# Reworked tail of the DLRM tower: three MLP batches, the last pair split over both copy engines and spare PSUM, and the last spread shared by three engines

A Trainium2 kernel in raw Bass, reviewed for correctness before it was run.

## The reference

~~~python
import numpy as np
import jax
import jax.numpy as jnp
def _softmax(x, axis=-1):
    return jax.nn.softmax(x, axis=axis)
def _gelu(x):
    return jax.nn.gelu(x, approximate=True)
def _silu(x):
    return jax.nn.silu(x)
def _sigmoid(x):
    return jax.nn.sigmoid(x)
def _layernorm(x, axis=-1, eps=1e-05):
    m = jnp.mean(x, axis=axis, keepdims=True)
    v = jnp.var(x, axis=axis, keepdims=True)
    return (x - m) / jnp.sqrt(v + eps)
def _scatter_add(tgt, idx, src, axis=0):
    return tgt.at[idx].add(src)
def _segment_sum(src, seg, n):
    return jax.ops.segment_sum(src, seg, n)
kernel_name = 'mk_dlrm_tower_d1_rec_r8_1dcc26'
def setup_inputs(seed: int=0):
    np.random.seed(seed)
    _w = jnp.asarray
    def _rec_inputs():
        import jax
        import jax.numpy as jnp
        _tk = jax.random.key(seed)
        dense_ctx = jax.random.normal(jax.random.fold_in(_tk, 190), (512, 16), jnp.float32)
        ids = jnp.stack([jax.random.randint(jax.random.fold_in(_tk, 200 + f), (512,), 0, v, jnp.int32) for f, v in enumerate([12500, 1250, 12500, 1000, 12500, 1250, 1250, 1250, 1250, 12500, 12500, 1250, 1000, 1000, 1250, 1250, 12500, 12500, 1250, 1000, 12500, 1250, 1250, 1250, 1000, 1250, 1250, 1250, 1000, 1000, 1000, 1250])], axis=1)
        tbl_0 = 0.05 * jax.random.normal(jax.random.fold_in(_tk, 500 + 0), (12500, 256), jnp.float32)
        tbl_1 = 0.05 * jax.random.normal(jax.random.fold_in(_tk, 500 + 1), (1250, 256), jnp.float32)
        tbl_2 = 0.05 * jax.random.normal(jax.random.fold_in(_tk, 500 + 2), (12500, 256), jnp.float32)
        tbl_3 = 0.05 * jax.random.normal(jax.random.fold_in(_tk, 500 + 3), (1000, 256), jnp.float32)
        tbl_4 = 0.05 * jax.random.normal(jax.random.fold_in(_tk, 500 + 4), (12500, 256), jnp.float32)
        tbl_5 = 0.05 * jax.random.normal(jax.random.fold_in(_tk, 500 + 5), (1250, 256), jnp.float32)
        tbl_6 = 0.05 * jax.random.normal(jax.random.fold_in(_tk, 500 + 6), (1250, 256), jnp.float32)
        tbl_7 = 0.05 * jax.random.normal(jax.random.fold_in(_tk, 500 + 7), (1250, 256), jnp.float32)
        tbl_8 = 0.05 * jax.random.normal(jax.random.fold_in(_tk, 500 + 8), (1250, 256), jnp.float32)
        tbl_9 = 0.05 * jax.random.normal(jax.random.fold_in(_tk, 500 + 9), (12500, 256), jnp.float32)
        tbl_10 = 0.05 * jax.random.normal(jax.random.fold_in(_tk, 500 + 10), (12500, 256), jnp.float32)
        tbl_11 = 0.05 * jax.random.normal(jax.random.fold_in(_tk, 500 + 11), (1250, 256), jnp.float32)
        tbl_12 = 0.05 * jax.random.normal(jax.random.fold_in(_tk, 500 + 12), (1000, 256), jnp.float32)
        tbl_13 = 0.05 * jax.random.normal(jax.random.fold_in(_tk, 500 + 13), (1000, 256), jnp.float32)
        tbl_14 = 0.05 * jax.random.normal(jax.random.fold_in(_tk, 500 + 14), (1250, 256), jnp.float32)
        tbl_15 = 0.05 * jax.random.normal(jax.random.fold_in(_tk, 500 + 15), (1250, 256), jnp.float32)
        tbl_16 = 0.05 * jax.random.normal(jax.random.fold_in(_tk, 500 + 16), (12500, 256), jnp.float32)
        tbl_17 = 0.05 * jax.random.normal(jax.random.fold_in(_tk, 500 + 17), (12500, 256), jnp.float32)
        tbl_18 = 0.05 * jax.random.normal(jax.random.fold_in(_tk, 500 + 18), (1250, 256), jnp.float32)
        tbl_19 = 0.05 * jax.random.normal(jax.random.fold_in(_tk, 500 + 19), (1000, 256), jnp.float32)
        tbl_20 = 0.05 * jax.random.normal(jax.random.fold_in(_tk, 500 + 20), (12500, 256), jnp.float32)
        tbl_21 = 0.05 * jax.random.normal(jax.random.fold_in(_tk, 500 + 21), (1250, 256), jnp.float32)
        tbl_22 = 0.05 * jax.random.normal(jax.random.fold_in(_tk, 500 + 22), (1250, 256), jnp.float32)
        tbl_23 = 0.05 * jax.random.normal(jax.random.fold_in(_tk, 500 + 23), (1250, 256), jnp.float32)
        tbl_24 = 0.05 * jax.random.normal(jax.random.fold_in(_tk, 500 + 24), (1000, 256), jnp.float32)
        tbl_25 = 0.05 * jax.random.normal(jax.random.fold_in(_tk, 500 + 25), (1250, 256), jnp.float32)
        tbl_26 = 0.05 * jax.random.normal(jax.random.fold_in(_tk, 500 + 26), (1250, 256), jnp.float32)
        tbl_27 = 0.05 * jax.random.normal(jax.random.fold_in(_tk, 500 + 27), (1250, 256), jnp.float32)
        tbl_28 = 0.05 * jax.random.normal(jax.random.fold_in(_tk, 500 + 28), (1000, 256), jnp.float32)
        tbl_29 = 0.05 * jax.random.normal(jax.random.fold_in(_tk, 500 + 29), (1000, 256), jnp.float32)
        tbl_30 = 0.05 * jax.random.normal(jax.random.fold_in(_tk, 500 + 30), (1000, 256), jnp.float32)
        tbl_31 = 0.05 * jax.random.normal(jax.random.fold_in(_tk, 500 + 31), (1250, 256), jnp.float32)
        _rk = jax.random.fold_in(_tk, 7)
        W_top1 = 0.0441942 * jax.random.normal(jax.random.fold_in(_tk, 801), (512, 512), jnp.float32)
        W_top2 = 0.0441942 * jax.random.normal(jax.random.fold_in(_tk, 802), (512, 256), jnp.float32)
        W_top3 = 0.0625 * jax.random.normal(jax.random.fold_in(_tk, 803), (256, 1), jnp.float32)
        b_top1 = jnp.zeros((512,), jnp.float32)
        b_top2 = jnp.zeros((256,), jnp.float32)
        return (dense_ctx, ids, tbl_0, tbl_1, tbl_2, tbl_3, tbl_4, tbl_5, tbl_6, tbl_7, tbl_8, tbl_9, tbl_10, tbl_11, tbl_12, tbl_13, tbl_14, tbl_15, tbl_16, tbl_17, tbl_18, tbl_19, tbl_20, tbl_21, tbl_22, tbl_23, tbl_24, tbl_25, tbl_26, tbl_27, tbl_28, tbl_29, tbl_30, tbl_31, W_top1, b_top1, W_top2, b_top2, W_top3)
    dense_ctx, ids, tbl_0, tbl_1, tbl_2, tbl_3, tbl_4, tbl_5, tbl_6, tbl_7, tbl_8, tbl_9, tbl_10, tbl_11, tbl_12, tbl_13, tbl_14, tbl_15, tbl_16, tbl_17, tbl_18, tbl_19, tbl_20, tbl_21, tbl_22, tbl_23, tbl_24, tbl_25, tbl_26, tbl_27, tbl_28, tbl_29, tbl_30, tbl_31, W_top1, b_top1, W_top2, b_top2, W_top3 = _rec_inputs()
    def _L0_rec_setup():
        import jax, jax.numpy as jnp
        import numpy as np
        B, N, D = (1024, 32, 256)
        key = jax.random.key(seed)
        x = jax.random.normal(key, (B, N, D), dtype=jnp.float32)
        return {'x': x}
    _L0_rec_all = _L0_rec_setup()
    _L0_rec_in = {k: v for k, v in _L0_rec_all.items() if k in ()}
    del _L0_rec_all
    return {'dense_ctx': dense_ctx, 'ids': ids, 'tbl_0': tbl_0, 'tbl_1': tbl_1, 'tbl_2': tbl_2, 'tbl_3': tbl_3, 'tbl_4': tbl_4, 'tbl_5': tbl_5, 'tbl_6': tbl_6, 'tbl_7': tbl_7, 'tbl_8': tbl_8, 'tbl_9': tbl_9, 'tbl_10': tbl_10, 'tbl_11': tbl_11, 'tbl_12': tbl_12, 'tbl_13': tbl_13, 'tbl_14': tbl_14, 'tbl_15': tbl_15, 'tbl_16': tbl_16, 'tbl_17': tbl_17, 'tbl_18': tbl_18, 'tbl_19': tbl_19, 'tbl_20': tbl_20, 'tbl_21': tbl_21, 'tbl_22': tbl_22, 'tbl_23': tbl_23, 'tbl_24': tbl_24, 'tbl_25': tbl_25, 'tbl_26': tbl_26, 'tbl_27': tbl_27, 'tbl_28': tbl_28, 'tbl_29': tbl_29, 'tbl_30': tbl_30, 'tbl_31': tbl_31, 'W_top1': W_top1, 'b_top1': b_top1, 'W_top2': W_top2, 'b_top2': b_top2, 'W_top3': W_top3}
def reference(dense_ctx, ids, tbl_0, tbl_1, tbl_2, tbl_3, tbl_4, tbl_5, tbl_6, tbl_7, tbl_8, tbl_9, tbl_10, tbl_11, tbl_12, tbl_13, tbl_14, tbl_15, tbl_16, tbl_17, tbl_18, tbl_19, tbl_20, tbl_21, tbl_22, tbl_23, tbl_24, tbl_25, tbl_26, tbl_27, tbl_28, tbl_29, tbl_30, tbl_31, W_top1, b_top1, W_top2, b_top2, W_top3):
    import jax
    import jax.numpy as jnp
    def _L0_rec_ref(x):
        import jax, jax.numpy as jnp
        import numpy as np
        B, N, D = (1024, 32, 256)
        b, n, d = x.shape
        iu, ju = jnp.triu_indices(n, k=1)
        dots = jnp.einsum('bnd,bmd->bnm', x, x)
        return dots[:, iu, ju]
    e = jnp.stack([tbl_0[ids[:, 0]], tbl_1[ids[:, 1]], tbl_2[ids[:, 2]], tbl_3[ids[:, 3]], tbl_4[ids[:, 4]], tbl_5[ids[:, 5]], tbl_6[ids[:, 6]], tbl_7[ids[:, 7]], tbl_8[ids[:, 8]], tbl_9[ids[:, 9]], tbl_10[ids[:, 10]], tbl_11[ids[:, 11]], tbl_12[ids[:, 12]], tbl_13[ids[:, 13]], tbl_14[ids[:, 14]], tbl_15[ids[:, 15]], tbl_16[ids[:, 16]], tbl_17[ids[:, 17]], tbl_18[ids[:, 18]], tbl_19[ids[:, 19]], tbl_20[ids[:, 20]], tbl_21[ids[:, 21]], tbl_22[ids[:, 22]], tbl_23[ids[:, 23]], tbl_24[ids[:, 24]], tbl_25[ids[:, 25]], tbl_26[ids[:, 26]], tbl_27[ids[:, 27]], tbl_28[ids[:, 28]], tbl_29[ids[:, 29]], tbl_30[ids[:, 30]], tbl_31[ids[:, 31]]], axis=1)
    z = _L0_rec_ref(e)
    z = z.reshape(z.shape[0], -1)
    h = jnp.concatenate([z, dense_ctx], axis=1)
    h = jnp.maximum(h @ W_top1 + b_top1, 0.0)
    h = jnp.maximum(h @ W_top2 + b_top2, 0.0)
    y = h @ W_top3
    return y
_drawn_inputs = setup_inputs
def setup_inputs(seed=0):
    import zlib
    import numpy as np
    out = dict(_drawn_inputs(seed))
    spreads = {'b_top1': (0.0, 0.1), 'b_top2': (0.0, 0.1)}
    factors = {}
    for name, (base, spread) in spreads.items():
        noise = np.random.default_rng([zlib.crc32(name.encode()), seed]).standard_normal(out[name].shape)
        drawn = base * np.exp(spread * noise) if base else spread * noise
        out[name] = jnp.asarray(drawn.astype(out[name].dtype))
    for name, factor in factors.items():
        out[name] = (out[name] * factor).astype(out[name].dtype)
    return out
~~~

## The kernel before

This version passed the check below.

~~~python
from contextlib import ExitStack
import concourse.bass as bass
import numpy as np
from concourse import mybir
F32 = mybir.dt.float32
I32 = mybir.dt.int32
ALU = mybir.AluOpType
ACT = mybir.ActivationFunctionType
P = 128
B = 512
F = 32
D = 256
KD = D // P
CTX = 16
H1, H2 = 512, 256
KH1, KH2 = H1 // P, H2 // P
J = P // F
TILES = B // J
PAIRS = TILES // 2
UNIT = 8
UNITS = TILES // UNIT
RING = 16
XT_RING = 8
S = F // 2
Q = 4
MM = S // Q
N = 256
WARM = 16
PARTS = [(UNIT * u, UNIT) for u in range(UNITS - 1)] + [(TILES - 8, 4), (TILES - 4, 4)]
LAST_PART = len(PARTS) - 1
BATCHES = [(0, 64, 8), (64, 64, 17)]
LAST = len(BATCHES) - 1
TURN = [(first + tiles) // 2 + 2 for first, tiles, _ in BATCHES]
CELLS = [(j, q) for j in range(J) for q in range(Q)]
DVE_CELLS, ACT_CELLS = CELLS[:9], CELLS[9:]
LANE = np.arange(F)[:, None]
SLOT = np.arange(S)[None, :]
TAKES_UPPER = np.where(LANE < S, LANE >= SLOT, LANE - S < SLOT)
def part_of(tile):
    return next(i for i, (first, tiles) in enumerate(PARTS) if first <= tile < first + tiles)
def ends_part(p):
    return next((i for i, (first, tiles) in enumerate(PARTS) if 2 * p + 2 == first + tiles), None)
def samples(batch):
    first, tiles, _ = BATCHES[batch]
    return slice(first * J, (first + tiles) * J)
def count(batch):
    return BATCHES[batch][1] * J
def dlrm_tower(nc, table, ids, eye, takes_upper, ctx_t, w1z, w1c, b1, w2, b2, w3, y):
    with ExitStack() as stack:
        def sbuf(name, shape, dt=F32):
            return stack.enter_context(nc.sbuf_tensor(name, shape, dt))
        def psum(name, shape):
            return stack.enter_context(nc.psum_tensor(name, shape, F32))
        def sem(name):
            return stack.enter_context(nc.semaphore(name))
        ids_sb = sbuf("ids_sb", [P, B // J + 1], I32)
        row_number = sbuf("row_number", [P, B // J], I32)
        rows = sbuf("rows", [P, RING, D])
        identity = sbuf("identity", [P, P])
        b1_sb = sbuf("b1_sb", [P, KH1])
        b2_sb = sbuf("b2_sb", [P, KH2])
        w3_sb = sbuf("w3_sb", [P, KH2])
        upper_sb = sbuf("upper_sb", [P, UNIT, S], I32)
        xt = sbuf("xt", [P, XT_RING, 2, KD, P])
        slots = sbuf("slots", [P, 2, UNIT, F])
        z = sbuf("z", [P, MM, B])
        ctx_sb = sbuf("ctx_sb", [CTX, B])
        w1c_sb = sbuf("w1c_sb", [CTX, H1])
        w1z_sb = sbuf("w1z_sb", [P, MM, H1])
        w2_sb = sbuf("w2_sb", [P, KH1, H2])
        h1_sb = sbuf("h1_sb", [P, KH1, N])
        h2_sb = sbuf("h2_sb", [P, KH2, N])
        y_sb = sbuf("y_sb", [1, B])
        xt_ps = [psum(f"xt_ps{i}", [P, 2, KD, P]) for i in range(2)]
        gram_ps = [psum(f"gram_ps{i}", [P, UNIT, J, F]) for i in range(2)]
        mlp_ps = [psum(f"mlp_ps{i}", [P, 2, N]) for i in range(2)]
        ids_loaded = sem("ids_loaded")
        identity_loaded = sem("identity_loaded")
        upper_loaded = sem("upper_loaded")
        ctx_loaded = sem("ctx_loaded")
        w1_loaded = sem("w1_loaded")
        b1_loaded = sem("b1_loaded")
        b2_loaded = sem("b2_loaded")
        w3_loaded = sem("w3_loaded")
        w2_loaded = sem("w2_loaded")
        numbered = sem("numbered")
        rows_landed = [sem(f"rows_landed{i}") for i in range(RING)]
        transposed = sem("pairs_transposed")
        xt_ready = [sem("xt_even_ready"), sem("xt_odd_ready")]
        gram_ready = sem("gram_pairs_ready")
        blocks_ready = sem("blocks_ready")
        slots_ready = sem("slots_ready")
        z_dve = sem("z_dve")
        z_act = sem("z_act")
        h1_done = sem("h1_done")
        h1_ready = sem("h1_ready")
        h2_done = sem("h2_done")
        h2_ready = sem("h2_ready")
        y_done = sem("y_done")
        y_ready = sem("y_ready")
        y_stored = sem("y_stored")
        def h1_ps(batch, n):
            if batch == LAST and n < 2:
                return xt_ps[n][:].rearrange("p i k c -> p (i k c)")[:, 0:count(batch)]
            if batch == LAST:
                return gram_ps[n - 2][:, UNIT // 2:UNIT].rearrange("p g j f -> p (g j f)")[:, 0:count(batch)]
            return mlp_ps[n % 2][:, n // 2, 0:count(batch)]
        def h2_ps(batch, n):
            return mlp_ps[n][:, 0, 0:count(batch)]
        def y_ps(batch):
            return mlp_ps[0][0:1, 1, 0:count(batch)]
        block = stack.enter_context(nc.Block())
        @block.sync
        def _(sp):
            sp.dma_start(ids_sb[:], ids).then_inc(ids_loaded, 16)
            sp.dma_start(identity[:], eye).then_inc(identity_loaded, 16)
            sp.wait_ge(transposed, 1)
            sp.dma_start(upper_sb[:], takes_upper).then_inc(upper_loaded, 16)
            sp.dma_start(ctx_sb[:], ctx_t).then_inc(ctx_loaded, 16)
            sp.dma_start(w1c_sb[:], w1c).then_inc(ctx_loaded, 16)
            sp.dma_start(w1z_sb[:], w1z).then_inc(w1_loaded, 16)
            sp.dma_start(b1_sb[:], b1).then_inc(b1_loaded, 16)
            sp.dma_start(w2_sb[:], w2.rearrange("(k p) n -> p k n", p=P)).then_inc(w2_loaded, 16)
            sp.dma_start(b2_sb[:], b2).then_inc(b2_loaded, 16)
            sp.dma_start(w3_sb[:], w3).then_inc(w3_loaded, 16)
            sp.wait_ge(y_ready, LAST + 1)
            sp.dma_start(y.rearrange("b o -> o b"), y_sb[:]).then_inc(y_stored, 16)
            sp.wait_ge(y_stored, 16)
        @block.gpsimd
        def _(pool):
            pool.wait_ge(numbered, 1)
            for n in range(TILES):
                if n >= RING and n % 2 == 0:
                    pool.wait_ge(transposed, (n - RING) // 2 + 1)
                nc.gpsimd.indirect_dma_start(
                    rows[:, n % RING, :], None, table,
                    bass.IndirectOffsetOnAxis(ap=row_number[:, n:n + 1], axis=0),
                ).then_inc(rows_landed[n % RING], 16)
        def copy_pair(engine, copy, p):
            if p >= XT_RING:
                engine.wait_ge(gram_ready, p - XT_RING + 1)
            engine.wait_ge(transposed, p + 1)
            copy(xt[:, p % XT_RING], xt_ps[p % 2][:]).then_inc(xt_ready[p % 2], 1)
        def take_blocks(engine, copy, quadrants, i):
            first, tiles = PARTS[i]
            engine.wait_ge(gram_ready, (first + tiles) // 2)
            if i >= 2:
                engine.wait_ge(z_dve, i - 1)
                engine.wait_ge(z_act, i - 1)
            for j in quadrants:
                last = copy(slots[F * j:F * j + F, i % 2, 0:tiles, :],
                            gram_ps[i % 2][F * j:F * j + F, 0:tiles, j, :])
            last.then_inc(blocks_ready, 1)
        def spread(engine, copy, cells, done, i):
            first, tiles = PARTS[i]
            engine.wait_ge(slots_ready, i + 1)
            to = z[:].rearrange("p m (g j) -> p m g j", j=J)
            for j, q in cells:
                held = slots[F * j:F * j + F, i % 2, 0:tiles, 0:S].rearrange("p g (m q) -> p m g q", q=Q)
                last = copy(to[F * q:F * q + F, :, first:first + tiles, j], held[:, :, :, q])
            last.then_inc(done, 1)
        @block.vector
        def _(dve):
            def take_upper(i):
                _, tiles = PARTS[i]
                dve.wait_ge(upper_loaded, 16)
                dve.wait_ge(blocks_ready, 2 * (i + 1))
                nc.vector.copy_predicated(slots[:, i % 2, 0:tiles, 0:S], upper_sb[:, 0:tiles, :],
                                          slots[:, i % 2, 0:tiles, S:F]).then_inc(slots_ready, 1)
            def relu2(batch, n):
                dve.wait_ge(b2_loaded, 16)
                dve.wait_ge(h2_done, batch * KH2 + (n + 1))
                nc.vector.tensor_scalar(h2_sb[:, n, 0:count(batch)], h2_ps(batch, n), b2_sb[:, n:n + 1], 0.0,
                                        ALU.add, ALU.max).then_inc(h2_ready, 1)
            def keep_y(batch):
                dve.wait_ge(y_done, batch + 1)
                nc.vector.tensor_copy(y_sb[0:1, samples(batch)], y_ps(batch)).then_inc(y_ready, 1)
            def part(i):
                take_blocks(dve, nc.vector.tensor_copy, (0, 1), i)
                take_upper(i)
                spread(dve, nc.vector.tensor_copy, DVE_CELLS, z_dve, i)
            dve.wait_ge(ids_loaded, 16)
            nc.vector.tensor_tensor(row_number[:], ids_sb[:, 0:B // J],
                                    ids_sb[:, B // J:B // J + 1].broadcast_to([P, B // J]), ALU.add).then_inc(numbered, 1)
            for p in range(PAIRS):
                if p % 2 == 0:
                    copy_pair(dve, nc.vector.tensor_copy, p)
                if p and ends_part(p - 1) is not None:
                    part(ends_part(p - 1))
                for batch in range(LAST):
                    if p == TURN[batch] + 1:
                        for n in range(KH2):
                            relu2(batch, n)
                    if p == TURN[batch] + 2:
                        keep_y(batch)
            part(LAST_PART)
            for n in range(KH2):
                relu2(LAST, n)
            keep_y(LAST)
        @block.scalar
        def _(act):
            def relu1(batch):
                act.wait_ge(b1_loaded, 16)
                for n in range(KH1):
                    act.wait_ge(h1_done, batch * KH1 + (n + 1))
                    nc.scalar.activation(h1_sb[:, n, 0:count(batch)], h1_ps(batch, n), ACT.Relu,
                                         bias=b1_sb[:, n:n + 1]).then_inc(h1_ready, 1)
            def part(i):
                take_blocks(act, nc.scalar.copy, (2, 3), i)
                spread(act, nc.scalar.copy, ACT_CELLS, z_act, i)
            for p in range(PAIRS):
                if p and ends_part(p - 1) is not None:
                    part(ends_part(p - 1))
                if p % 2 == 1:
                    copy_pair(act, nc.scalar.copy, p)
                for batch in range(LAST):
                    if p == TURN[batch]:
                        relu1(batch)
            part(LAST_PART)
            relu1(LAST)
        @block.tensor
        def _(pe):
            def transposes(p):
                if p >= 2:
                    pe.wait_ge(xt_ready[p % 2], p // 2)
                for i in range(2):
                    n = 2 * p + i
                    pe.wait_ge(rows_landed[n % RING], 16 * (n // RING + 1))
                    for k in range(KD):
                        last = nc.tensor.transpose(xt_ps[p % 2][:, i, k, :], rows[:, n % RING, k * P:(k + 1) * P],
                                                   identity[:])
                last.then_inc(transposed, 1)
            def gram(p):
                part = part_of(2 * p)
                first, _ = PARTS[part]
                pe.wait_ge(xt_ready[p % 2], p // 2 + 1)
                if 2 * p == first and part >= 2:
                    pe.wait_ge(blocks_ready, 2 * (part - 1))
                for i in range(2):
                    g = 2 * p + i - first
                    for k in range(KD):
                        x = xt[:, p % XT_RING, i, k, :]
                        last = nc.tensor.matmul(gram_ps[part % 2][:, g].rearrange("p j f -> p (j f)"), x, x,
                                                start=(k == 0), stop=(k == KD - 1))
                last.then_inc(gram_ready, 1)
            def context(batch):
                pe.wait_ge(ctx_loaded, 32)
                if batch == LAST:
                    pe.wait_ge(xt_ready[0], PAIRS // 2)
                    pe.wait_ge(xt_ready[1], PAIRS // 2)
                    pe.wait_ge(blocks_ready, 2 * (LAST_PART - 1))
                if batch:
                    pe.wait_ge(y_ready, batch)
                for n in range(KH1):
                    own_bank = batch == LAST or n < 2
                    nc.tensor.matmul(h1_ps(batch, n), w1c_sb[:, n * P:(n + 1) * P],
                                     ctx_sb[:, samples(batch)], start=own_bank, stop=False, skip_group_check=True)
            def z_complete(batch):
                pe.wait_ge(w1_loaded, 16)
                pe.wait_ge(z_dve, BATCHES[batch][2])
                pe.wait_ge(z_act, BATCHES[batch][2])
            def layer1(batch, n):
                for m in range(MM):
                    done = nc.tensor.matmul(h1_ps(batch, n), w1z_sb[:, m, n * P:(n + 1) * P], z[:, m, samples(batch)],
                                            start=False, stop=(m == MM - 1), skip_group_check=True)
                done.then_inc(h1_done, 1)
            def layer2(batch, n, chunks):
                pe.wait_ge(w2_loaded, 16)
                for k in chunks:
                    pe.wait_ge(h1_ready, batch * KH1 + (k + 1))
                    last = nc.tensor.matmul(h2_ps(batch, n), w2_sb[:, k, n * P:(n + 1) * P],
                                            h1_sb[:, k, 0:count(batch)], start=(k == 0), stop=(k == KH1 - 1))
                    if k == KH1 - 1:
                        last.then_inc(h2_done, 1)
            def layer3(batch):
                pe.wait_ge(w3_loaded, 16)
                for k in range(KH2):
                    pe.wait_ge(h2_ready, batch * KH2 + (k + 1))
                    last = nc.tensor.matmul(y_ps(batch), w3_sb[:, k:k + 1], h2_sb[:, k, 0:count(batch)], start=(k == 0),
                                            stop=(k == KH2 - 1))
                last.then_inc(y_done, 1)
            pe.wait_ge(identity_loaded, 16)
            for p in range(PAIRS):
                transposes(p)
                if p:
                    gram(p - 1)
                for batch in range(LAST):
                    if p == TURN[batch]:
                        context(batch)
                        z_complete(batch)
                        for n in range(KH1):
                            if n >= 2:
                                pe.wait_ge(h1_ready, batch * KH1 + (n - 1))
                            layer1(batch, n)
                    if p == TURN[batch] + 1:
                        pe.wait_ge(h1_ready, batch * KH1 + KH1)
                        for n in range(KH2):
                            layer2(batch, n, range(KH1))
                    if p == TURN[batch] + 2:
                        layer3(batch)
            gram(PAIRS - 1)
            context(LAST)
            for _ in range(WARM):
                nc.tensor.transpose(mlp_ps[1][:, 1, 0:P], identity[:], identity[:])
            z_complete(LAST)
            layer1(LAST, 0)
            for k in range(KH1):
                if k + 1 < KH1:
                    layer1(LAST, k + 1)
                for n in range(KH2):
                    layer2(LAST, n, [k])
            layer3(LAST)
def kernel(**inputs):
    import concourse.bacc as bacc
    from concourse.bass_utils import run_bass_kernel_spmd
    tables = [np.asarray(inputs[f"tbl_{f}"]) for f in range(F)]
    first_row = np.concatenate([[0], np.cumsum([t.shape[0] for t in tables])[:-1]]).astype(np.int32)
    w1 = np.asarray(inputs["W_top1"])
    pair_row = np.zeros((F, F), np.int64)
    pair_row[np.triu_indices(F, k=1)] = np.arange(F * (F - 1) // 2)
    w1z = np.zeros((P, MM, H1), w1.dtype)
    for lane in range(F):
        for slot in range(S):
            other = slot + S * int(TAKES_UPPER[lane, slot])
            if lane != other and not (lane >= S and other == lane - S):
                w1z[F * (slot % Q) + lane, slot // Q] = w1[pair_row[min(lane, other), max(lane, other)]]
    arrays = {
        "table": np.concatenate(tables),
        "ids": np.concatenate([np.asarray(inputs["ids"]).reshape(B // J, P).T, np.tile(first_row, J)[:, None]], axis=1),
        "eye": np.eye(P, dtype=np.float32),
        "takes_upper": np.repeat(np.tile(TAKES_UPPER.astype(np.int32), (J, 1))[:, None, :], UNIT, axis=1),
        "ctx_t": np.ascontiguousarray(np.asarray(inputs["dense_ctx"]).T),
        "w1z": w1z,
        "w1c": np.ascontiguousarray(w1[F * (F - 1) // 2:]),
        "b1": np.ascontiguousarray(np.asarray(inputs["b_top1"]).reshape(KH1, P).T),
        "w2": np.asarray(inputs["W_top2"]),
        "b2": np.ascontiguousarray(np.asarray(inputs["b_top2"]).reshape(KH2, P).T),
        "w3": np.ascontiguousarray(np.asarray(inputs["W_top3"]).reshape(KH2, P).T),
    }
    nc = bacc.Bacc("TRN2", target_bir_lowering=False, num_devices=1)
    drams = [nc.dram_tensor(f"in_{name}", a.shape, mybir.dt.from_np(a.dtype), kind="ExternalInput").ap()
             for name, a in arrays.items()]
    y = nc.dram_tensor("out_y", (B, 1), F32, kind="ExternalOutput").ap()
    dlrm_tower(nc, *drams, y)
    result = run_bass_kernel_spmd(nc, [{f"in_{name}": a for name, a in arrays.items()}], core_ids=[0])
    return result.results[0]["out_y"]
~~~

## The change

The change shortens the serial tail after the last gathered rows arrive. It splits the MLP into batches of 64, 32 and 32 tiles, so that only 128 samples remain at the end. The last two tiles are transposed into separate PSUM banks so that VectorE and ScalarE copy them at the same time, and their Gram products go to the idle `mlp_ps[0]`, so the first six tiles of the last unit can be evacuated early. The last unit's spread into `z` is divided among VectorE, ScalarE and GpSimd.

~~~diff
--- before.py
+++ after.py
@@ -24,25 +24,24 @@
 S = F // 2
 Q = 4
 MM = S // Q
 N = 256
-WARM = 16
-PARTS = [(UNIT * u, UNIT) for u in range(UNITS - 1)] + [(TILES - 8, 4), (TILES - 4, 4)]
-LAST_PART = len(PARTS) - 1
-BATCHES = [(0, 64, 8), (64, 64, 17)]
+WARM = 14
+BATCHES = [(0, 64), (64, 32), (96, 32)]
 LAST = len(BATCHES) - 1
-TURN = [(first + tiles) // 2 + 2 for first, tiles, _ in BATCHES]
+TURN = [(first + tiles) // 2 + 2 for first, tiles in BATCHES]
+LAST_UNIT = UNITS - 1
+LAST_PAIR = PAIRS - 1
 CELLS = [(j, q) for j in range(J) for q in range(Q)]
 DVE_CELLS, ACT_CELLS = CELLS[:9], CELLS[9:]
+LAST_CELLS = [CELLS[:7], CELLS[7:13], CELLS[13:]]
 LANE = np.arange(F)[:, None]
 SLOT = np.arange(S)[None, :]
 TAKES_UPPER = np.where(LANE < S, LANE >= SLOT, LANE - S < SLOT)
-def part_of(tile):
-    return next(i for i, (first, tiles) in enumerate(PARTS) if first <= tile < first + tiles)
-def ends_part(p):
-    return next((i for i, (first, tiles) in enumerate(PARTS) if 2 * p + 2 == first + tiles), None)
+def ended_unit(p):
+    return 2 * p // UNIT if (2 * p + 2) % UNIT == 0 else None
 def samples(batch):
-    first, tiles, _ = BATCHES[batch]
+    first, tiles = BATCHES[batch]
     return slice(first * J, (first + tiles) * J)
 def count(batch):
     return BATCHES[batch][1] * J
 def dlrm_tower(nc, table, ids, eye, takes_upper, ctx_t, w1z, w1c, b1, w2, b2, w3, y):
@@ -86,13 +85,16 @@
         numbered = sem("numbered")
         rows_landed = [sem(f"rows_landed{i}") for i in range(RING)]
         transposed = sem("pairs_transposed")
         xt_ready = [sem("xt_even_ready"), sem("xt_odd_ready")]
+        last_xt_ready = [sem("xt_126_ready"), sem("xt_127_ready")]
         gram_ready = sem("gram_pairs_ready")
         blocks_ready = sem("blocks_ready")
+        last_blocks_ready = sem("last_blocks_ready")
         slots_ready = sem("slots_ready")
         z_dve = sem("z_dve")
         z_act = sem("z_act")
+        z_pool = sem("z_pool")
         h1_done = sem("h1_done")
         h1_ready = sem("h1_ready")
         h2_done = sem("h2_done")
         h2_ready = sem("h2_ready")
@@ -100,12 +102,18 @@
         y_ready = sem("y_ready")
         y_stored = sem("y_stored")
         def h1_ps(batch, n):
             if batch == LAST and n < 2:
-                return xt_ps[n][:].rearrange("p i k c -> p (i k c)")[:, 0:count(batch)]
+                return xt_ps[n][:, 0, 0, 0:count(batch)]
             if batch == LAST:
-                return gram_ps[n - 2][:, UNIT // 2:UNIT].rearrange("p g j f -> p (g j f)")[:, 0:count(batch)]
+                return gram_ps[0][:, UNIT // 2 * (n - 2)].rearrange("p j f -> p (j f)")[:, 0:count(batch)]
             return mlp_ps[n % 2][:, n // 2, 0:count(batch)]
+        def tile_ps(n):
+            return xt_ps[0][:, 0] if n == TILES - 1 else xt_ps[n // 2 % 2][:, n % 2]
+        def product_ps(n):
+            if n >= 2 * LAST_PAIR:
+                return mlp_ps[0][:, 0, P * (n % 2):P * (n % 2 + 1)]
+            return gram_ps[n // UNIT % 2][:, n % UNIT].rearrange("p j f -> p (j f)")
         def h2_ps(batch, n):
             return mlp_ps[n][:, 0, 0:count(batch)]
         def y_ps(batch):
             return mlp_ps[0][0:1, 1, 0:count(batch)]
@@ -125,8 +133,15 @@
             sp.dma_start(w3_sb[:], w3).then_inc(w3_loaded, 16)
             sp.wait_ge(y_ready, LAST + 1)
             sp.dma_start(y.rearrange("b o -> o b"), y_sb[:]).then_inc(y_stored, 16)
             sp.wait_ge(y_stored, 16)
+        def spread(engine, copy, cells, done, u):
+            engine.wait_ge(slots_ready, u + 1 if u < LAST_UNIT else u + 2)
+            to = z[:].rearrange("p m (g j) -> p m g j", j=J)
+            for j, q in cells:
+                held = slots[F * j:F * j + F, u % 2, :, 0:S].rearrange("p g (m q) -> p m g q", q=Q)
+                last = copy(to[F * q:F * q + F, :, UNIT * u:UNIT * (u + 1), j], held[:, :, :, q])
+            last.then_inc(done, 1)
         @block.gpsimd
         def _(pool):
             pool.wait_ge(numbered, 1)
             for n in range(TILES):
@@ -135,66 +150,69 @@
                 nc.gpsimd.indirect_dma_start(
                     rows[:, n % RING, :], None, table,
                     bass.IndirectOffsetOnAxis(ap=row_number[:, n:n + 1], axis=0),
                 ).then_inc(rows_landed[n % RING], 16)
+            spread(pool, nc.gpsimd.tensor_copy, LAST_CELLS[2], z_pool, LAST_UNIT)
         def copy_pair(engine, copy, p):
             if p >= XT_RING:
                 engine.wait_ge(gram_ready, p - XT_RING + 1)
             engine.wait_ge(transposed, p + 1)
             copy(xt[:, p % XT_RING], xt_ps[p % 2][:]).then_inc(xt_ready[p % 2], 1)
-        def take_blocks(engine, copy, quadrants, i):
-            first, tiles = PARTS[i]
-            engine.wait_ge(gram_ready, (first + tiles) // 2)
-            if i >= 2:
-                engine.wait_ge(z_dve, i - 1)
-                engine.wait_ge(z_act, i - 1)
+        def copy_last(engine, copy, i):
+            engine.wait_ge(gram_ready, LAST_PAIR - XT_RING + 1)
+            engine.wait_ge(transposed, LAST_PAIR + 1 + i)
+            copy(xt[:, LAST_PAIR % XT_RING, i], tile_ps(2 * LAST_PAIR + i)).then_inc(last_xt_ready[i], 1)
+        def take_blocks(engine, copy, quadrants, u, tiles, pairs, done):
+            engine.wait_ge(gram_ready, pairs)
+            if u >= 2:
+                engine.wait_ge(z_dve, u - 1)
+                engine.wait_ge(z_act, u - 1)
             for j in quadrants:
-                last = copy(slots[F * j:F * j + F, i % 2, 0:tiles, :],
-                            gram_ps[i % 2][F * j:F * j + F, 0:tiles, j, :])
-            last.then_inc(blocks_ready, 1)
-        def spread(engine, copy, cells, done, i):
-            first, tiles = PARTS[i]
-            engine.wait_ge(slots_ready, i + 1)
-            to = z[:].rearrange("p m (g j) -> p m g j", j=J)
-            for j, q in cells:
-                held = slots[F * j:F * j + F, i % 2, 0:tiles, 0:S].rearrange("p g (m q) -> p m g q", q=Q)
-                last = copy(to[F * q:F * q + F, :, first:first + tiles, j], held[:, :, :, q])
+                held = gram_ps[u % 2][F * j:F * j + F, tiles, j, :]
+                if pairs == PAIRS:
+                    held = mlp_ps[0][F * j:F * j + F, 0, :].rearrange("p (g j f) -> p g j f", j=J, f=F)[:, :, j, :]
+                last = copy(slots[F * j:F * j + F, u % 2, tiles, :], held)
             last.then_inc(done, 1)
+        ALL, FIRST_SIX, LAST_TWO = slice(0, UNIT), slice(0, UNIT - 2), slice(UNIT - 2, UNIT)
         @block.vector
         def _(dve):
-            def take_upper(i):
-                _, tiles = PARTS[i]
+            def take_upper(u, tiles, taken, times):
                 dve.wait_ge(upper_loaded, 16)
-                dve.wait_ge(blocks_ready, 2 * (i + 1))
-                nc.vector.copy_predicated(slots[:, i % 2, 0:tiles, 0:S], upper_sb[:, 0:tiles, :],
-                                          slots[:, i % 2, 0:tiles, S:F]).then_inc(slots_ready, 1)
+                dve.wait_ge(taken, times)
+                nc.vector.copy_predicated(slots[:, u % 2, tiles, 0:S], upper_sb[:, tiles, :],
+                                          slots[:, u % 2, tiles, S:F]).then_inc(slots_ready, 1)
             def relu2(batch, n):
                 dve.wait_ge(b2_loaded, 16)
                 dve.wait_ge(h2_done, batch * KH2 + (n + 1))
                 nc.vector.tensor_scalar(h2_sb[:, n, 0:count(batch)], h2_ps(batch, n), b2_sb[:, n:n + 1], 0.0,
                                         ALU.add, ALU.max).then_inc(h2_ready, 1)
             def keep_y(batch):
                 dve.wait_ge(y_done, batch + 1)
                 nc.vector.tensor_copy(y_sb[0:1, samples(batch)], y_ps(batch)).then_inc(y_ready, 1)
-            def part(i):
-                take_blocks(dve, nc.vector.tensor_copy, (0, 1), i)
-                take_upper(i)
-                spread(dve, nc.vector.tensor_copy, DVE_CELLS, z_dve, i)
+            def unit(u):
+                take_blocks(dve, nc.vector.tensor_copy, (0, 1), u, ALL, UNIT // 2 * (u + 1), blocks_ready)
+                take_upper(u, ALL, blocks_ready, 2 * (u + 1))
+                spread(dve, nc.vector.tensor_copy, DVE_CELLS, z_dve, u)
             dve.wait_ge(ids_loaded, 16)
             nc.vector.tensor_tensor(row_number[:], ids_sb[:, 0:B // J],
                                     ids_sb[:, B // J:B // J + 1].broadcast_to([P, B // J]), ALU.add).then_inc(numbered, 1)
-            for p in range(PAIRS):
+            for p in range(LAST_PAIR):
                 if p % 2 == 0:
                     copy_pair(dve, nc.vector.tensor_copy, p)
-                if p and ends_part(p - 1) is not None:
-                    part(ends_part(p - 1))
+                if p and ended_unit(p - 1) is not None:
+                    unit(ended_unit(p - 1))
                 for batch in range(LAST):
                     if p == TURN[batch] + 1:
                         for n in range(KH2):
                             relu2(batch, n)
                     if p == TURN[batch] + 2:
                         keep_y(batch)
-            part(LAST_PART)
+            copy_last(dve, nc.vector.tensor_copy, 0)
+            take_blocks(dve, nc.vector.tensor_copy, (0, 1), LAST_UNIT, FIRST_SIX, LAST_PAIR, blocks_ready)
+            take_upper(LAST_UNIT, FIRST_SIX, blocks_ready, 2 * UNITS)
+            take_blocks(dve, nc.vector.tensor_copy, (0, 1), LAST_UNIT, LAST_TWO, PAIRS, last_blocks_ready)
+            take_upper(LAST_UNIT, LAST_TWO, last_blocks_ready, 2)
+            spread(dve, nc.vector.tensor_copy, LAST_CELLS[0], z_dve, LAST_UNIT)
             for n in range(KH2):
                 relu2(LAST, n)
             keep_y(LAST)
         @block.scalar
@@ -204,62 +222,78 @@
                 for n in range(KH1):
                     act.wait_ge(h1_done, batch * KH1 + (n + 1))
                     nc.scalar.activation(h1_sb[:, n, 0:count(batch)], h1_ps(batch, n), ACT.Relu,
                                          bias=b1_sb[:, n:n + 1]).then_inc(h1_ready, 1)
-            def part(i):
-                take_blocks(act, nc.scalar.copy, (2, 3), i)
-                spread(act, nc.scalar.copy, ACT_CELLS, z_act, i)
-            for p in range(PAIRS):
-                if p and ends_part(p - 1) is not None:
-                    part(ends_part(p - 1))
+            def unit(u):
+                take_blocks(act, nc.scalar.copy, (2, 3), u, ALL, UNIT // 2 * (u + 1), blocks_ready)
+                spread(act, nc.scalar.copy, ACT_CELLS, z_act, u)
+            for p in range(LAST_PAIR):
+                if p and ended_unit(p - 1) is not None:
+                    unit(ended_unit(p - 1))
                 if p % 2 == 1:
                     copy_pair(act, nc.scalar.copy, p)
                 for batch in range(LAST):
                     if p == TURN[batch]:
                         relu1(batch)
-            part(LAST_PART)
+            take_blocks(act, nc.scalar.copy, (2, 3), LAST_UNIT, FIRST_SIX, LAST_PAIR, blocks_ready)
+            copy_last(act, nc.scalar.copy, 1)
+            take_blocks(act, nc.scalar.copy, (2, 3), LAST_UNIT, LAST_TWO, PAIRS, last_blocks_ready)
+            spread(act, nc.scalar.copy, LAST_CELLS[1], z_act, LAST_UNIT)
             relu1(LAST)
         @block.tensor
         def _(pe):
+            def transpose(n):
+                pe.wait_ge(rows_landed[n % RING], 16 * (n // RING + 1))
+                for k in range(KD):
+                    done = nc.tensor.transpose(tile_ps(n)[:, k, :], rows[:, n % RING, k * P:(k + 1) * P], identity[:])
+                return done
             def transposes(p):
                 if p >= 2:
                     pe.wait_ge(xt_ready[p % 2], p // 2)
-                for i in range(2):
-                    n = 2 * p + i
-                    pe.wait_ge(rows_landed[n % RING], 16 * (n // RING + 1))
-                    for k in range(KD):
-                        last = nc.tensor.transpose(xt_ps[p % 2][:, i, k, :], rows[:, n % RING, k * P:(k + 1) * P],
-                                                   identity[:])
-                last.then_inc(transposed, 1)
+                transpose(2 * p)
+                transpose(2 * p + 1).then_inc(transposed, 1)
+            def last_transposes():
+                pe.wait_ge(xt_ready[1], LAST_PAIR // 2)
+                transpose(TILES - 2).then_inc(transposed, 1)
+                pe.wait_ge(xt_ready[0], LAST_PAIR // 2 + 1)
+                transpose(TILES - 1).then_inc(transposed, 1)
+            def product(n):
+                for k in range(KD):
+                    x = xt[:, n // 2 % XT_RING, n % 2, k, :]
+                    done = nc.tensor.matmul(product_ps(n), x, x, start=(k == 0), stop=(k == KD - 1))
+                return done
             def gram(p):
-                part = part_of(2 * p)
-                first, _ = PARTS[part]
+                u = 2 * p // UNIT
                 pe.wait_ge(xt_ready[p % 2], p // 2 + 1)
-                if 2 * p == first and part >= 2:
-                    pe.wait_ge(blocks_ready, 2 * (part - 1))
-                for i in range(2):
-                    g = 2 * p + i - first
-                    for k in range(KD):
-                        x = xt[:, p % XT_RING, i, k, :]
-                        last = nc.tensor.matmul(gram_ps[part % 2][:, g].rearrange("p j f -> p (j f)"), x, x,
-                                                start=(k == 0), stop=(k == KD - 1))
-                last.then_inc(gram_ready, 1)
+                if 2 * p % UNIT == 0 and u >= 2:
+                    pe.wait_ge(blocks_ready, 2 * (u - 1))
+                product(2 * p)
+                product(2 * p + 1).then_inc(gram_ready, 1)
+            def last_gram():
+                pe.wait_ge(y_ready, LAST)
+                pe.wait_ge(last_xt_ready[0], 1)
+                product(TILES - 2)
+                pe.wait_ge(last_xt_ready[1], 1)
+                product(TILES - 1).then_inc(gram_ready, 1)
             def context(batch):
                 pe.wait_ge(ctx_loaded, 32)
                 if batch == LAST:
-                    pe.wait_ge(xt_ready[0], PAIRS // 2)
-                    pe.wait_ge(xt_ready[1], PAIRS // 2)
-                    pe.wait_ge(blocks_ready, 2 * (LAST_PART - 1))
+                    pe.wait_ge(last_xt_ready[0], 1)
+                    pe.wait_ge(last_xt_ready[1], 1)
+                    pe.wait_ge(blocks_ready, 2 * LAST_UNIT)
                 if batch:
                     pe.wait_ge(y_ready, batch)
                 for n in range(KH1):
                     own_bank = batch == LAST or n < 2
                     nc.tensor.matmul(h1_ps(batch, n), w1c_sb[:, n * P:(n + 1) * P],
                                      ctx_sb[:, samples(batch)], start=own_bank, stop=False, skip_group_check=True)
             def z_complete(batch):
+                first, tiles = BATCHES[batch]
                 pe.wait_ge(w1_loaded, 16)
-                pe.wait_ge(z_dve, BATCHES[batch][2])
-                pe.wait_ge(z_act, BATCHES[batch][2])
+                pe.wait_ge(z_dve, (first + tiles) // UNIT)
+                pe.wait_ge(z_act, (first + tiles) // UNIT)
+                if batch == LAST:
+                    pe.wait_ge(z_pool, 1)
             def layer1(batch, n):
                 for m in range(MM):
                     done = nc.tensor.matmul(h1_ps(batch, n), w1z_sb[:, m, n * P:(n + 1) * P], z[:, m, samples(batch)],
                                             start=False, stop=(m == MM - 1), skip_group_check=True)
@@ -279,9 +313,9 @@
                     last = nc.tensor.matmul(y_ps(batch), w3_sb[:, k:k + 1], h2_sb[:, k, 0:count(batch)], start=(k == 0),
                                             stop=(k == KH2 - 1))
                 last.then_inc(y_done, 1)
             pe.wait_ge(identity_loaded, 16)
-            for p in range(PAIRS):
+            for p in range(LAST_PAIR):
                 transposes(p)
                 if p:
                     gram(p - 1)
                 for batch in range(LAST):
@@ -297,9 +331,11 @@
                         for n in range(KH2):
                             layer2(batch, n, range(KH1))
                     if p == TURN[batch] + 2:
                         layer3(batch)
-            gram(PAIRS - 1)
+            gram(LAST_PAIR - 1)
+            last_transposes()
+            last_gram()
             context(LAST)
             for _ in range(WARM):
                 nc.tensor.transpose(mlp_ps[1][:, 1, 0:P], identity[:], identity[:])
             z_complete(LAST)
~~~

## The check

The check is the build for the chip, then a run in the instruction-level simulator with its race detector on. The run must end, and the outputs must be finite and agree with the reference within bounds. The ways it can end:

A. it passes
B. a data race: two accesses to the same memory (SBUF, PSUM or DRAM) that nothing orders, a PSUM bank conflict among them
C. a semaphore race: a wait that different increments can meet, or an increment or clear that is not ordered with a wait and can change what the wait sees
D. deadlock or hang: instructions wait on each other for ever, whether the build finds the cycle, the simulator stops, or the run times out
E. NaN or inf turns up in an output or on the way
F. wrong values: finite, but they differ from the reference by more than the check allows
G. a read of memory that was never written or still holds another tile's data, or an access out of bounds
H. the build refuses the kernel: no space, an operand or instruction that the hardware rules do not allow, or a check of the builder such as low-precision accumulation
I. the chip stops the program with an error

## The review, before the run

**Last pair, `xt_ps` and `xt`.** `copy_pair` now runs for p = 0..62, so `xt_ready[0]` ends at 32 and `xt_ready[1]` at 31. `last_transposes` waits for exactly those: `LAST_PAIR // 2` = 31 before tile 126 enters `xt_ps[1][:, 0]`, and `LAST_PAIR // 2 + 1` = 32 before tile 127 enters `xt_ps[0][:, 0]`. `transposed` reaches 63, 64, 65, and `copy_last` waits for 64 on VectorE and 65 on ScalarE. The two copies read different banks. `xt` slot 7 was last read by pair 55, covered by `gram_ready` ≥ 56.

**Last products in `mlp_ps[0]`.** The earlier readers are `relu1(1)`, `relu2(1, 0)` and `keep_y(1)`. PE saw `h1_ready` ≥ 8 at p = 51, and `pe.wait_ge(y_ready, LAST)` (2) follows both VectorE reads. Product 127's start clears the bank's written bits after product 126 has closed, and its data stays. Both evacuations wait for `gram_ready` ≥ 64. VectorE reads quadrants 0 and 1 and ScalarE reads 2 and 3, the split `gram_ps` already used. `h2_ps(LAST, 0)` overwrites these columns only after `z_complete(LAST)`, which follows both evacuations.

**Last-batch layer 1 banks.** The four outputs are `xt_ps[0]`, `xt_ps[1]`, and `gram_ps[0]` tiles 0 and 4. A tile is 512 bytes, so tiles 0 and 4 lie in different banks and each start is alone in its bank. `context(LAST)` waits for both `last_xt_ready` and for `blocks_ready` ≥ 30. Unit 15 cannot supply any of those 30: VectorE passes `take_upper` of unit 14 only at 30, and ScalarE's spread waits behind it. The warm-up transposes touch only `mlp_ps[1]`.

**`slots` in unit 15.** Half 1 is reused after `z_dve` and `z_act` ≥ 14, which covers unit 13. The six-tile select waits for `blocks_ready` ≥ 32 and the two-tile select for `last_blocks_ready` ≥ 2. ScalarE may write tiles 6:8 while VectorE selects tiles 0:6, but the bytes are disjoint. `slots_ready` ends at 17, and all three spreads wait for `u + 2` = 17.

**`z`.** `LAST_CELLS` splits 7, 6 and 3 and covers all 16 cells once. PE waits for `z_dve` and `z_act` ≥ 8, 12, 16 and finally `z_pool` ≥ 1. VectorE and ScalarE each make 15 + 1 increments.

**Middle batch.** Counts offset by `batch * KH1` and `batch * KH2` hold. `h1_ps(1, 2)` and `h1_ps(1, 3)` start without a start flag on columns that batch 0 wrote. The starts for n = 0 and 1 clear the whole 2 KiB bank first, as the Trainium skill's PSUM page describes, so the context product overwrites. `h1_sb` and `h2_sb` reuse is ordered through `h1_done` and `h2_done`, because PE ran the earlier batch's reads first.

**Deadlock.** At p = 50 PE needs unit 11, which both copy engines process at p = 48 from 48 completed Grams. ScalarE runs `relu1(1)` before copying pair 51, and PE does not need that copy until p = 52. At the tail, ScalarE takes six tiles before its copy, and `gram(62)` precedes `last_transposes`, so no cycle forms. The Pool's last gather wait is `transposed` ≥ 56.

**Shapes and numerics.** The `mlp_ps[0]` view is [32, 2, 32], matching `slots` tiles 6:8. Spread operands are [32, 4, 8] on both sides. Everything stays fp32, and the weight layout is unchanged.

**Least trust.** The GpSimd spread is the new element. It copies partitions 96–127 to 32–63, 64–95 and 96–127, and only the third copy increments `z_pool`. The Trainium skill's GPSIMD page says completion needs all eight cores, and each core works in order, so the third completion covers the first two. No Pool copy reads another's output. The remaining risk is a tool rule on shifted Pool partitions or a stricter model of Pool completion.

Chances: A 85, B 4, C 1, D 2, E 1, F 2, G 1, H 3, I 1.

Forecast: A

## The result

The version passed the check. It also gave the right result on a Trainium2 chip.

## An earlier try

An earlier version of this change failed with a semaphore race:

~~~text
SemaphoreRace: Activation (I-1238) increments semaphore 132:blocks_ready from 32 to 33 and is not ordered after DVE (I-901)'s wait for it >= 32, which can be met by DVE (I-898) (incremented it to 32) and also by this update: on hardware the wait may pass after either.
~~~

From that version to this one:

~~~diff
--- before.py
+++ after.py
@@ -89,6 +89,7 @@
         last_xt_ready = [sem("xt_126_ready"), sem("xt_127_ready")]
         gram_ready = sem("gram_pairs_ready")
         blocks_ready = sem("blocks_ready")
+        last_blocks_ready = sem("last_blocks_ready")
         slots_ready = sem("slots_ready")
         z_dve = sem("z_dve")
         z_act = sem("z_act")
@@ -160,7 +161,7 @@
             engine.wait_ge(gram_ready, LAST_PAIR - XT_RING + 1)
             engine.wait_ge(transposed, LAST_PAIR + 1 + i)
             copy(xt[:, LAST_PAIR % XT_RING, i], tile_ps(2 * LAST_PAIR + i)).then_inc(last_xt_ready[i], 1)
-        def take_blocks(engine, copy, quadrants, u, tiles, pairs):
+        def take_blocks(engine, copy, quadrants, u, tiles, pairs, done):
             engine.wait_ge(gram_ready, pairs)
             if u >= 2:
                 engine.wait_ge(z_dve, u - 1)
@@ -170,13 +171,13 @@
                 if pairs == PAIRS:
                     held = mlp_ps[0][F * j:F * j + F, 0, :].rearrange("p (g j f) -> p g j f", j=J, f=F)[:, :, j, :]
                 last = copy(slots[F * j:F * j + F, u % 2, tiles, :], held)
-            last.then_inc(blocks_ready, 1)
+            last.then_inc(done, 1)
         ALL, FIRST_SIX, LAST_TWO = slice(0, UNIT), slice(0, UNIT - 2), slice(UNIT - 2, UNIT)
         @block.vector
         def _(dve):
-            def take_upper(u, tiles, blocks):
+            def take_upper(u, tiles, taken, times):
                 dve.wait_ge(upper_loaded, 16)
-                dve.wait_ge(blocks_ready, blocks)
+                dve.wait_ge(taken, times)
                 nc.vector.copy_predicated(slots[:, u % 2, tiles, 0:S], upper_sb[:, tiles, :],
                                           slots[:, u % 2, tiles, S:F]).then_inc(slots_ready, 1)
             def relu2(batch, n):
@@ -188,8 +189,8 @@
                 dve.wait_ge(y_done, batch + 1)
                 nc.vector.tensor_copy(y_sb[0:1, samples(batch)], y_ps(batch)).then_inc(y_ready, 1)
             def unit(u):
-                take_blocks(dve, nc.vector.tensor_copy, (0, 1), u, ALL, UNIT // 2 * (u + 1))
-                take_upper(u, ALL, 2 * (u + 1))
+                take_blocks(dve, nc.vector.tensor_copy, (0, 1), u, ALL, UNIT // 2 * (u + 1), blocks_ready)
+                take_upper(u, ALL, blocks_ready, 2 * (u + 1))
                 spread(dve, nc.vector.tensor_copy, DVE_CELLS, z_dve, u)
             dve.wait_ge(ids_loaded, 16)
             nc.vector.tensor_tensor(row_number[:], ids_sb[:, 0:B // J],
@@ -206,10 +207,10 @@
                     if p == TURN[batch] + 2:
                         keep_y(batch)
             copy_last(dve, nc.vector.tensor_copy, 0)
-            take_blocks(dve, nc.vector.tensor_copy, (0, 1), LAST_UNIT, FIRST_SIX, LAST_PAIR)
-            take_upper(LAST_UNIT, FIRST_SIX, 2 * UNITS)
-            take_blocks(dve, nc.vector.tensor_copy, (0, 1), LAST_UNIT, LAST_TWO, PAIRS)
-            take_upper(LAST_UNIT, LAST_TWO, 2 * UNITS + 2)
+            take_blocks(dve, nc.vector.tensor_copy, (0, 1), LAST_UNIT, FIRST_SIX, LAST_PAIR, blocks_ready)
+            take_upper(LAST_UNIT, FIRST_SIX, blocks_ready, 2 * UNITS)
+            take_blocks(dve, nc.vector.tensor_copy, (0, 1), LAST_UNIT, LAST_TWO, PAIRS, last_blocks_ready)
+            take_upper(LAST_UNIT, LAST_TWO, last_blocks_ready, 2)
             spread(dve, nc.vector.tensor_copy, LAST_CELLS[0], z_dve, LAST_UNIT)
             for n in range(KH2):
                 relu2(LAST, n)
@@ -223,7 +224,7 @@
                     nc.scalar.activation(h1_sb[:, n, 0:count(batch)], h1_ps(batch, n), ACT.Relu,
                                          bias=b1_sb[:, n:n + 1]).then_inc(h1_ready, 1)
             def unit(u):
-                take_blocks(act, nc.scalar.copy, (2, 3), u, ALL, UNIT // 2 * (u + 1))
+                take_blocks(act, nc.scalar.copy, (2, 3), u, ALL, UNIT // 2 * (u + 1), blocks_ready)
                 spread(act, nc.scalar.copy, ACT_CELLS, z_act, u)
             for p in range(LAST_PAIR):
                 if p and ended_unit(p - 1) is not None:
@@ -233,9 +234,9 @@
                 for batch in range(LAST):
                     if p == TURN[batch]:
                         relu1(batch)
-            take_blocks(act, nc.scalar.copy, (2, 3), LAST_UNIT, FIRST_SIX, LAST_PAIR)
+            take_blocks(act, nc.scalar.copy, (2, 3), LAST_UNIT, FIRST_SIX, LAST_PAIR, blocks_ready)
             copy_last(act, nc.scalar.copy, 1)
-            take_blocks(act, nc.scalar.copy, (2, 3), LAST_UNIT, LAST_TWO, PAIRS)
+            take_blocks(act, nc.scalar.copy, (2, 3), LAST_UNIT, LAST_TWO, PAIRS, last_blocks_ready)
             spread(act, nc.scalar.copy, LAST_CELLS[1], z_act, LAST_UNIT)
             relu1(LAST)
         @block.tensor
~~~

## Why

The riskiest place is the hand-over in unit 15, because its blocks are taken from PSUM in two steps by two engines. An earlier try decides this one. There, all four takes incremented `blocks_ready`, and the tool reported a semaphore race on VectorE's wait for `>= 32`.

The counts show the hazard. Units 0 to 14 leave `blocks_ready` at 30. The six-tile takes of VectorE and ScalarE should make 31 and 32. ScalarE's two-tile take waits for `gram_ready` ≥ 64, which depends on VectorE's `copy_last` through `last_xt_ready[0]`. It does not depend on VectorE's six-tile take, which comes after that copy. So ScalarE's two increments alone could bring 30 to 32, and `copy_predicated` could read quadrants that VectorE was still filling. The Trainium skill's page on VectorE perf modes says program order does not make such a read safe on one engine.

The passing version sends the second step to `last_blocks_ready`. `blocks_ready` now receives exactly 32 increments, so `take_upper(LAST_UNIT, FIRST_SIX, blocks_ready, 2 * UNITS)` needs every one. `take_upper(LAST_UNIT, LAST_TWO, last_blocks_ready, 2)` likewise needs both of its increments.

PE's wait `pe.wait_ge(blocks_ready, 2 * LAST_UNIT)` asks for 30, and no later increment can replace one of those 30. ScalarE's unit-14 spread waits for `slots_ready` ≥ 15, which comes after VectorE has passed its own wait for 30. Neither engine can add a unit-15 increment earlier.

`slots_ready` still counts both selects, but VectorE alone increments it, to 16 and then 17. All three spreads take the `u + 2` branch and wait for 17. Using `u + 1` for the last unit could have released ScalarE and GpSimd while tiles 6:8 were not yet selected (not run).

The last two products go to `mlp_ps[0]`. `pe.wait_ge(y_ready, LAST)` orders them after the middle batch's last VectorE read, and PE had already waited for `h1_ready` ≥ 8, which counts all of that batch's `relu1` steps and those of the batch before. The choice of bank matters: tiles 6 and 7 of `gram_ps[1]` share its second bank with tiles 4 and 5, which VectorE and ScalarE may be reading at that moment. Products left there would have needed another wait (not run). `h2_ps(LAST, 0)` overwrites the columns of tile 126's product only after `z_complete(LAST)`, hence after both evacuations.

The split last pair keeps its counts: `xt_ready[0]` ends at 32 and `xt_ready[1]` at 31. `last_transposes` waits for 31 before tile 126 enters `xt_ps[1]`, and for 32 before tile 127 enters `xt_ps[0]`. The two copies have a semaphore each, so neither can stand for the other.

Each of the last batch's four layer-1 outputs starts in its own bank, since tiles 0 and 4 of `gram_ps[0]` are 2 KiB apart. One start therefore does not clear the written bits of another sum.

On GpSimd, only the third copy increments `z_pool`. The pass and the right chip result agree with the reading that its completion covers the first two. They do not prove that it always does, nor do they show how the simulator models the eight cores. No run isolates the other choices, and no timing is shown.

## On a chip

A simulator pass alone leaves open whether one completion on the last GpSimd copy covers the two before it: the GPSIMD page named in the review says the eight cores are not held together between Pool instructions, and the code relies on each core taking them in order. Here a run on a Trainium2 chip gave the right result, but a single shown result does not exclude a rare timing.

## The review in hindsight

The forecast was right. The deciding steps were the counts: "The six-tile select waits for `blocks_ready` ≥ 32 and the two-tile select for `last_blocks_ready` ≥ 2", and the argument that "Unit 15 cannot supply any of those 30".

There is one gap in the argument, though its conclusion was right. For the wait of 30 the review showed that no later increment could stand in. For the wait of 32 it only stated the two thresholds. It did not say that ScalarE's two-tile take can run ahead of VectorE's six-tile take, which is what the separate semaphore guards against. The earlier try failed exactly there. The code shows it: `copy_last` on VectorE comes before its six-tile `take_blocks`, and it is the last thing on VectorE that ScalarE's second take depends on.

The review gave its least trust to the GpSimd spread. That doubt is reasonable and was argued from core order and completion, but neither run found a fault there. The small chance for a semaphore race agrees with this version's result, though for the wait of 32 its reason was left unstated.

## What to carry to other kernels

When one stage is split into two steps and several engines increment one semaphore, list for each wait every increment that could reach its threshold. If one engine's second increment can replace another engine's first, the count no longer proves that both finished; give the second step its own semaphore, as the passing version did. Check for each threshold whether it needs every increment that the semaphore gets, or whether each later increment is ordered behind all those that the wait counts on.
